# A change to a kernel

A Trainium2 kernel in raw Bass. Each change is traced through the code before it is run; then its result is given, and at the end why.

## The inputs

From the reference program:

~~~python
kernel_name = 'mk_gnn_preln_d4_gnn_r32_cd4fd2'
~~~

The reference program's inputs, by name, type and shape:

~~~text
x: float32 [3125, 64]
src: int32 [53125]
dst: int32 [53125]
edge_attr_64: float32 [53125, 64]
edge_weight: float32 [53125]
L1_gnn_W: float32 [64, 64]
L1_gnn_b: float32 [64]
L2_gnn_W_self: float32 [64, 64]
L2_gnn_W_neigh: float32 [64, 64]
L3_gnn_msg_W1: float32 [192, 128]
L3_gnn_msg_b1: float32 [128]
L3_gnn_msg_W2: float32 [128, 64]
L3_gnn_msg_b2: float32 [64]
L3_gnn_node_W1: float32 [128, 128]
L3_gnn_node_b1: float32 [128]
L3_gnn_node_W2: float32 [128, 64]
L3_gnn_node_b2: float32 [64]
L3_gnn_ln_scale: float32 [64]
L3_gnn_ln_offset: float32 [64]
~~~

## The kernel

This version passes the check below. Parts that the changes do not touch are left out, as marked.

~~~python
from contextlib import ExitStack
import concourse.bass as bass
from concourse import mybir
F32 = mybir.dt.float32
F16 = mybir.dt.float16
BF16 = mybir.dt.bfloat16
I32 = mybir.dt.int32
ALU = mybir.AluOpType
ACT = mybir.ActivationFunctionType
AX = mybir.AxisListType
N = 3125
E = 53125
D = 64
HID = 128
P = 128
NC = -(-N // P)
NPAD = NC * P
LASTN = N - (NC - 1) * P
T = -(-E // P)
FULL = E // P
TAIL = E - FULL * P
G = 4
Q = 4
IT = T // (G * Q)
ROUNDS = -(-NC // 4)
# ... lines 26 to 28 left out
W = 128
assert T == G * Q * IT
WIDE = -(-N // 16) * 16
LAST_ROWS = WIDE - (NC - 1) * P
PAIRS = T // 2
PW = 20
PC = NC * PW
PS = 8
ITB = PAIRS // PS
AW = N - 1 + PW
KC = 20
SUB, KS = 32, 6
SUBS = P // SUB
KD = SUBS * KS
TK = T + KC
# ... lines 44 to 46 left out
GW = 64
GROUPS = T // G
EARLY = 3 * 4 * P + 12
HALVES = (slice(0, 12), slice(12, NC))
PIECES = (slice(0, 7), slice(7, 13), slice(13, 19), slice(19, NC))
# ... lines 52 to 57 stand in the diff
NPASS = 7
def general_path(nc, sem, base_row, x, src, dst, edge_attr, edge_weight, w1, b1, w2s, w2n, mw1, mb1, mw2, mb2,
                 nw1, nb1, nw2, nb2, ln_scale, ln_offset, out):
    with ExitStack() as ctx:
        def sb(name, shape, dt=F32):
            return ctx.enter_context(nc.sbuf_tensor(name, shape, dt))
# ... lines 64 to 73 left out
        wcol = sb("general_wcol", [P, 4 * P])
        ident = sb("general_ident", [P, P])
# ... lines 76 to 81 left out
        w1_sb = sb("general_w1_sb", [D, D])
# ... lines 83 to 101 left out
        cur = sb("general_cur", [GP, NC, D])
        tmp = sb("general_tmp", [GP, NC, D])
        total = sb("general_total", [GP, NC, D])
        st_a = sb("general_st_a", [GP, NC])
        st_b = sb("general_st_b", [GP, NC])
# ... lines 107 to 113 left out
        acc_t = sb("general_acc_t", [D, N + W])
# ... lines 115 to 117 left out
        X = sb("general_X", [P, Q, G, 2 * D])
# ... lines 119 to 127 left out
        big = ctx.enter_context(nc.psum_tensor("general_big", [P, 4, 512], F32))
        seg = ctx.enter_context(nc.psum_tensor("general_seg", [P, 4, 512], F32))
        big_nodes = big[:, :, :].rearrange("p a b -> p (a b)")[0:GP, 0:NC * D].rearrange("p (c d) -> p c d", d=D)
# ... lines 131 to 134 left out
        gathered = [sem(f"gathered{q}") for q in range(Q)]
        idx_ready = [sem(f"idx_ready{q}") for q in range(Q)]
        onehot_ready = [sem(f"onehot_ready{q}") for q in range(Q)]
        seg_done = [sem(f"seg_done{q}") for q in range(Q)]
# ... lines 139 to 148 left out
        acc_step = sem("acc_step")
        dve_chain = sem("dve_chain")
# ... lines 151 to 156 left out
        ev = sem
        def on_sync(sp):
# ... lines 159 to 186 left out
            def l3_loads(it, q, base, edges):
# ... lines 188 to 199 left out
                _, nodes = nc.values_load_multi_w_load_instructions(
# ... lines 201 to 261 left out
        def on_scalar(act):
            for free in x_t_ready + hid_ready + msg_ready:
                act.sem_inc(free, 1)
            def copy_idx(n, g, it, q):
                act.wait_ge(seg_done[q], 1 + n)
                nc.scalar.copy(idx[:, q, :], src_i[:, bass.ds(it * (Q * G) + q * G, G)]).then_inc(idx_ready[q], 1)
# ... lines 268 to 318 left out
        def on_tensor(pe):
# ... lines 320 to 367 left out
            rows = lambda q, j: X[:, q, j, 0:D]
# ... lines 369 to 407 left out
            with pe.Fori(0, IT) as it:
                for s in range(Q + 3):
# ... lines 410 to 417 left out
                    if 1 <= s <= Q:
# ... lines 419 to 425 left out
                        for j in range(G):
                            op = nc.tensor.matmul(big[:, 2 + r, j * P:(j + 1) * P], prw[:, q, j, :],
                                                  onehot_t[:, q, j * P:(j + 1) * P], start=False, stop=True,
                                                  skip_group_check=True)
# ... lines 430 to 467 left out
        def on_vector(dve):
# ... lines 469 to 471 left out
            def link(op):
                links[0] += 1
                op.then_inc(dve_chain, 1)
                dve.wait_ge(dve_chain, links[0])
            def per_node(v):
                return v[:, :].rearrange("p (c a) -> p c a", a=1).broadcast_to([GP, NC, D])
# ... lines 478 to 496 left out
            def edge_pass(n, weighted=False, acc=acc_t, rows=D, l3=False):
                with dve.Fori(0, IT) as it:
# ... lines 499 to 512 left out
                    for q in range(Q):
                        base = it * (Q * G) + q * G
                        bank = q % 2 if l3 else q
                        _, nodes = nc.values_load_multi_w_load_instructions(
# ... lines 517 to 519 left out
                        for j in range(G):
                            dve.wait_ge(acc_step, Q * G + n * T + base + j)
                            window = acc[:, bass.ds(nodes[j], W)]
# ... lines 523 to 615 left out
def dense_path(nc, sem, base_row, pair_row, x, src, dst, edge_attr, edge_weight, w1, b1, w2s, w2n, mw1, mb1, mw2, mb2,
               nw1, nb1, nw2, nb2, ln_scale, ln_offset, out):
    with ExitStack() as ctx:
        def sb(name, shape, dt=F32):
            return ctx.enter_context(nc.sbuf_tensor(name, shape, dt))
# ... lines 621 to 624 left out
        A = sb("A", [P, NC, AW], F16)
        a_words = A[:, :, :].rearrange("p s d -> p (s d)").bitcast(F32)
        carved = {"prep": 0, "l3": 0}
        def carve(phase, n):
            at = carved[phase]
# ... lines 630 to 644 left out
        wcol = sb("wcol", [P, TK])
        ident = sb("ident", [P, P])
        iota_p = sb("iota_p", [P, 1])
        iota_8 = sb("iota_8", [P, P, 8], F16)
        iota_r = sb("iota_r", [P, PC], F16)
# ... lines 650 to 652 left out
        w1_sb = sb("w1_sb", [D, D])
# ... lines 654 to 656 left out
        cur = sb("cur", [P, NC, D])
        pair = sb("pair", [P, NC * 2 * D])
        acc_mem = sb("acc_mem", [P, (8 * PC + 2 * 8 * P + 4 * TK) // 2])
        st_a = sb("st_a", [P, NC])
        st_b = sb("st_b", [P, NC])
# ... lines 662 to 664 left out
        dinv0 = sb("dinv0", [P, NC])
        dinv0sq = sb("dinv0sq", [P, NC])
# ... lines 667 to 701 stand in the diff
        hot_d = cur_h[:, 0:SUB * KD].rearrange("p (v k) -> p v k", k=KD)
        iota_d = cur_h[:, SUB * KD:2 * SUB * KD].rearrange("p (v u k) -> p v u k", u=SUBS, k=KS)
        w_near = cur_h[:, 2 * SUB * KD:2 * SUB * KD + 4 * KD].bitcast(BF16).rearrange("p (t v) -> p t v", v=4)
        w_res = src_i[:, 0:T].bitcast(F32)
        X = carve("l3", Q * G * 2 * D).rearrange("p (q j d) -> p q j d", q=Q, j=G)
        onehot3 = carve("l3", Q * G * GW).rearrange("p (q j w) -> p q j w", q=Q, j=G)
# ... lines 708 to 726 left out
        nw2_sb = carve("l3", D)
        nb2_bc = carve("l3", D)
# ... lines 729 to 734 stand in the diff
        big_nodes = big[:, :, :].rearrange("p a b -> p (a b)")[:, 0:NC * D].rearrange("p (c d) -> p c d", d=D)
        banks = [big[:, b, :] for b in range(4)] + [seg[:, b, :] for b in range(4)]
# ... lines 737 to 740 left out
        lanes_ready, hot_r_ready = sem("lanes_ready"), sem("hot_r_ready")
        window_built, window_kept = sem("window_built"), sem("window_kept")
        hot_d_ready, hot_d_used = sem("hot_d_ready"), sem("hot_d_used")
        bases_loaded = sem("bases_loaded")
        gathered = [sem(f"gathered{q}") for q in range(Q)]
        idx_ready = [sem(f"idx_ready{q}") for q in range(Q)]
        onehot_ready = [sem(f"onehot_ready{q}") for q in range(Q)]
        seg_done = [sem(f"seg_done{q}") for q in range(Q)]
# ... lines 749 to 758 left out
        acc_step = sem("acc_step")
        dve_chain = sem("dve_chain")
# ... lines 761 to 764 left out
        ev = sem
        def round_nodes(n, k):
            return big[:, (n * ROUNDS + k) % 4, 0:4 * D].rearrange("p (c d) -> p c d", d=D)
        def per_node(v):
            return v[:, :].rearrange("p (c a) -> p c a", a=1).broadcast_to([P, NC, D])
        def load_nodes(eng, row, at, n, top):
            _, v = nc.values_load_multi_w_load_instructions(
                row[0:1, bass.ds(at, n)], engines=[eng.engine], min_val=0, max_val=top,
                skip_runtime_bounds_check_because="node or tile numbers, bounded where they were made")
            return v
# ... lines 775 to 800 left out
        def load_bases(act):
            act.wait_ge(pads, 4)
            for c in range(4):
                tiles = min(P, T - c * P)
# ... lines 805 to 813 left out
            nc.scalar.copy(st_d[:, 0:1], ones[:, :]).then_inc(fills, 1)
        def on_sync(sp):
            sp.wait_ge(ev("drel_t_ready"), 1)
            flat_t = drel_t.rearrange("p (c e) -> p c e", e=P)
            sp.dma_start(drel_flat[0:3 * P * P].rearrange("(c p e) -> p c e", p=P, e=P), flat_t[:, 0:3, :]).then_inc(drel_stored, 16)
# ... lines 819 to 827 stand in the diff
                         (mb1_sb, mb1.rearrange("(p a) -> p a", a=1)), (mw2_sb, mw2),
                         (nw1_ah[0:D, :], nw1[D:2 * D, :]), (nw1_ah[D:2 * D, :], nw1[0:D, :]),
# ... lines 830 to 841 left out
            def l3_loads(it, q, base, edges):
                sp.wait_ge(hid_done[q % 2], 1 + 2 * it + q // 2)
                if edges == G * P:
                    sp.dma_start(X[:, q, :, D:2 * D],
                                 edge_attr[bass.ds(base * P, G * P), :].rearrange("(j e) d -> e j d", e=P)).then_inc(edges_loaded[q], 16)
# ... lines 847 to 865 left out
            sp.dma_start(out[(NC - 1) * P:N, :], xs[0:LASTN, NC - 1, :]).then_inc(ev("out_stored"), 16)
            sp.wait_ge(ev("out_stored"), 48)
        def pad_edges(pool):
# ... lines 869 to 875 left out
            pool.memset(ident[:, :], 0.0).then_inc(ev("ident_cleared"), 1)
# ... lines 877 to 885 left out
            pool.memset(hot_l[:, 1, :, :], 0.0).then_inc(fills, 1)
        def on_gpsimd(pool):
            pool_links = [0]
            def pool_link(op):
                pool_links[0] += 1
                op.then_inc(pool_chain, 1)
# ... lines 892 to 900 stand in the diff
                            pool.indirect_dma_start(
                                out=rows[:, q, j, 0:D], out_offset=None, in_=table,
                                in_offset=bass.IndirectOffsetOnAxis(ap=idx[:, q, j:j + 1], axis=0)).then_inc(gathered[q], 16)
            def rows_summed(it, q):
                pool.wait_ge(seg_done[q], 1 + it)
# ... lines 906 to 910 left out
            pool.tensor_tensor(drel_t.rearrange("p (c e) -> p c e", e=P), dst_t.rearrange("p (c e) -> p c e", e=P),
                               group_base_f.rearrange("p (c a) -> p c a", a=1).broadcast_to([P, 4, P]),
                               ALU.subtract).then_inc(ev("drel_t_ready"), 1)
# ... lines 914 to 916 left out
            pool.tensor_tensor(total, xs[:, :, :], per_node(st_c), ALU.subtract).then_inc(ev("centred0"), 1)
# ... lines 918 to 921 left out
            pool.memset(A[:, :, N - PW:AW], 0.0).then_inc(ev("edges_cleared"), 1)
# ... lines 923 to 946 left out
        def steps(eng, stages):
            longest = max(lag for lag, _ in stages)
            peeled = -(-longest // Q)
            def one_step(it, s, first, last):
                for lag, f in stages:
                    if first <= s - lag < last:
                        f(it + (s - lag) // Q, (s - lag) % Q)
            for s in range(peeled * Q):
                one_step(0, s, 0, GROUPS)
            with eng.Fori(peeled, IT) as it:
                for s in range(Q):
                    one_step(it, s, -longest, Q)
            for s in range(longest):
                one_step(IT, s, -longest, 0)
        def copy_idx(it, q):
            nc.scalar.copy(idx[:, q, :], src_i[:, bass.ds(it * (Q * G) + q * G, G)]).then_inc(idx_ready[q], 1)
        def on_scalar(act):
# ... lines 964 to 979 left out
            def keep_windows(it, degrees):
                bases = load_nodes(act, pair_row, it * PS, PS, N - 1)
                for k in range(PS):
                    act.wait_ge(window_built, it * PS + (PS + 1 + k))
                    act.wait_ge(window_kept, it * PS + (k + 4))
                    nc.scalar.copy(A[:, :, bass.ds(bases[k], PW)],
                                   big[:, k % 4, 0:PC].rearrange("p (s d) -> p s d", d=PW)).then_inc(window_kept, 1)
                    if degrees and k == PS - 2:
                        act.wait_ge(hot_d_used, it)
                        nc.scalar.copy(deg[:, bass.ds(it - 1, 1), :], seg[:, 0:1, 0:4]).then_inc(ev("deg_kept"), 1)
# ... lines 990 to 993 left out
            nc.scalar.copy(src_i[:, :], banks[5][:, 0:TK]).then_inc(ev("src_kept"), 1)
            def copy_sums(n):
                for k in range(ROUNDS):
                    cols = min(4 * P, WIDE - 4 * k * P)
                    act.wait_ge(ev("sums_ps"), n * ROUNDS + k + 1)
                    if n * ROUNDS + k >= 2:
                        act.wait_ge(ev("sums_nodes"), n * ROUNDS + k - 1)
                    nc.scalar.copy(sums_t[:, k % 2, 0:cols], seg[:, 2 + k % 2, 0:cols]).then_inc(ev("sums_t"), 1)
# ... lines 1002 to 1004 left out
            for q in range(Q):
                copy_idx(0, q)
# ... lines 1007 to 1021 stand in the diff
                n = min(4, NC - 4 * k) * P
                act.wait_ge(ev("h_ps_L2"), k + 1)
                if k >= 2:
                    act.wait_ge(ev("turn2_used"), k - 1)
                nc.scalar.copy(turn2_ring[:, k % 2, 0:n], seg[:, k % 2, 0:n]).then_inc(ev("h_t_L2"), 1)
            for k in range(ROUNDS):
                n = min(4, NC - 4 * k) * P
                act.wait_ge(ev("h_ps_L3"), k + 1)
                nc.scalar.copy(h_t[:, 4 * k * P:4 * k * P + n], seg[D:2 * D, k % 4, 0:n]).then_inc(ev("h_t_L3"), 1)
            for k in range(ROUNDS):
                chunks = min(4, NC - 4 * k)
                act.wait_ge(ev("pr_ps"), k + 1)
                nc.scalar.copy(pr_sb[:, 4 * k:4 * k + chunks, :],
                               big[:, k % 4, 0:chunks * HID].rearrange("p (c h) -> p c h", h=HID)).then_inc(ev("pr_copied"), 1)
# ... lines 1036 to 1043 left out
            def copy_rows(it, q):
# ... lines 1045 to 1047 left out
                nc.scalar.copy(x_t[:, r, :], big[:, r, :]).then_inc(x_t_ready[r], 1)
            def hidden(it, q):
                r, k = q % 2, it * 2 + q // 2
                act.wait_ge(hid_done[r], k + 3)
                act.wait_ge(msg_done[r], k + 1)
                nc.scalar.activation(hid_t[:, r, :], big[:, 2 + r, :], ACT.Relu, bias=mb1_sb).then_inc(hid_ready[r], 1)
            def message(it, q):
# ... lines 1055 to 1063 stand in the diff
            for k in range(ROUNDS):
                n = min(4, NC - 4 * k) * P
                act.wait_ge(ev("y1_ps"), k + 1)
                if k >= 2:
                    act.wait_ge(ev("y1_used"), k - 1)
                nc.scalar.activation(y1_t[:, k % 2, 0:n], seg[:, k % 4, 0:n], ACT.Relu, bias=nb1_sb).then_inc(ev("y1_ready"), 1)
        def on_tensor(pe):
# ... lines 1071 to 1074 left out
            pe.sem_inc(window_built, PS)
# ... lines 1076 to 1126 left out
            pe.wait_ge(window_kept, PAIRS + 4)
            def dense_sums(n):
# ... lines 1129 to 1140 left out
                for k in range(ROUNDS):
# ... lines 1142 to 1144 left out
                    for s in range(NC):
                        if k == 0:
# ... lines 1147 to 1152 stand in the diff
                    if k:
                        turn_round(k - 1)
                turn_round(ROUNDS - 1)
            for n in range(3):
# ... lines 1157 to 1189 stand in the diff
            pe.wait_ge(ev("nb_ready"), 1)
            for k in range(ROUNDS + 1):
# ... lines 1192 to 1211 left out
            for k in range(ROUNDS):
# ... lines 1213 to 1215 left out
                for c in range(4 * k, min(4 * k + 4, NC)):
                    op = nc.tensor.matmul(big[:, k % 4, (c % 4) * HID:(c % 4 + 1) * HID], h_t[:, c * P:(c + 1) * P], mw1_r, start=True, stop=True)
                op.then_inc(ev("pr_ps"), 1)
            pe.wait_ge(ev("pr_copied"), ROUNDS)
            pe.wait_ge(ld_l3, 15 * 16)
# ... lines 1221 to 1227 stand in the diff
                    op = nc.tensor.transpose(big[:, r, j * P:(j + 1) * P], X[:, q, j, :], ident[:, :])
                op.then_inc(transposed[r], 1)
            def hidden_sums(it, q):
# ... lines 1231 to 1236 left out
                nc.tensor.matmul(big[:, 2 + r, :], prw[:, q, :], onehot_t[:, q, :], start=False, stop=True).then_inc(hid_done[r], 1)
            def message_sums(it, q):
# ... lines 1239 to 1242 left out
                for j in range(G):
                    op = nc.tensor.matmul(seg[:, 2 + r, j * D:(j + 1) * D], hid_t[:, r, j * P:(j + 1) * P],
                                          mw2_sb, start=False, stop=True, skip_group_check=True)
                op.then_inc(msg_done[r], 1)
# ... lines 1247 to 1260 stand in the diff
                    cols = slice(4 * k * P, 4 * k * P + n)
                    if k >= 4:
                        pe.wait_ge(ev("y1_ready"), k - 3)
                    nc.tensor.matmul(seg[:, k % 4, 0:n], nw1_ah, acc_mem[:, cols], start=True, stop=True).then_inc(ev("y1_ps"), 1)
# ... lines 1265 to 1270 left out
        def on_vector(dve):
            dve.sem_inc(acc_step, Q)
            links = [0]
            def link(op):
                links[0] += 1
                op.then_inc(dve_chain, 1)
                dve.wait_ge(dve_chain, links[0])
# ... lines 1278 to 1295 left out
            def split3(value, parts, rest):
                link(dve.tensor_copy(parts(0), value))
                link(dve.tensor_tensor(rest, value, parts(0), ALU.subtract))
                link(dve.tensor_copy(parts(1), rest))
# ... lines 1300 to 1306 stand in the diff
                        op = dve.tensor_scalar(onehot[:, q, j, :], iota_r[:, 0:GW], drel[:, bass.ds(t, 1)], wcol[:, bass.ds(t, 1)],
                                               ALU.is_equal, ALU.mult)
# ... lines 1309 to 1320 stand in the diff
                dve.tensor_scalar(onehot_t[:, q, :], drel_bc[:, q, :], iota_p[0:GW, 0:1], None, ALU.is_equal).then_inc(onehot_t_ready[q], 1)
            dve.wait_ge(ld_edges, 13 * 16)
# ... lines 1323 to 1328 left out
            dve.tensor_scalar(src_lo, raw_src, P - 1, None, ALU.bitwise_and).then_inc(ev("src_lo_ready"), 1)
            link(dve.tensor_scalar(src_hi, raw_src, 7, None, ALU.logical_shift_right))
            link(dve.scalar_tensor_tensor(key_rest, src_hi, float(PW), raw_dst, ALU.mult, ALU.add))
            dve.tensor_tensor(rows_of(key_r_t), rows_of(key_rest), per_tile(pair_base), ALU.subtract).then_inc(ev("key_r_t_ready"), 1)
            dve.wait_ge(ev("key_r_t_ready"), 1)
            link(dve.tensor_tensor(rows_of(key_rest), rows_of(raw_dst), per_tile(next_base), ALU.not_equal))
            dve.scalar_tensor_tensor(key_b_t, key_rest, float(NO_KEY), src_hi, ALU.mult, ALU.add).then_inc(ev("key_b_t_ready"), 1)
# ... lines 1336 to 1341 left out
            dve.tensor_scalar(st_c[:, :], st_a[:, :], 1.0 / D, None, ALU.mult).then_inc(ev("mean0_ready"), 1)
# ... lines 1343 to 1352 left out
            def same_as(out_, keys, lanes, wide):
                return dve.tensor_tensor(out_, keys.rearrange("p (a k) -> p a k", a=1).broadcast_to([P, lanes, wide]),
                                         iota_8[:, 0:lanes, 0:wide], ALU.is_equal)
            def window_hots(it, degrees):
                for h in range(2):
# ... lines 1358 to 1360 left out
                    for k in range(4 * h, 4 * h + 4):
# ... lines 1362 to 1365 left out
                        op.then_inc(hot_r_ready, 1)
                        if degrees and k == 2:
                            dve.wait_ge(ev("rel_ready"), it * SUBS)
                            dve.wait_ge(hot_d_used, it - 1)
                            dve.tensor_tensor(hot_d, rel.rearrange("p (a k) -> p a k", a=1).broadcast_to([P, SUB, KD]),
                                              iota_d.rearrange("p v u k -> p v (u k)"), ALU.is_equal).then_inc(hot_d_ready, 1)
# ... lines 1372 to 1385 left out
            link(dve.tensor_scalar(squared[:, 0, :], st_c[:, :], 1.0 / D, EPS, ALU.mult, ALU.add))
            link(dve.tensor_scalar(squared[:, 1, :], deg[:, :, 0], 1.0, None, ALU.max))
            link(dve.tensor_copy(rdeg[:, :], squared[:, 1, :]))
            link(dve.tensor_scalar(st_c[:, :], deg[:, :, 0], 0.0, None, ALU.is_gt))
# ... lines 1390 to 1402 stand in the diff
            link(dve.tensor_scalar(deg[:, :, 1], st_c[:, :], 1.0, None, ALU.add))
            link(dve.tensor_scalar(dinv1[:, :], deg[:, :, 1], 0.0, None, ALU.is_gt))
            link(dve.tensor_tensor(st_c[:, :], deg[:, :, 1], dinv1[:, :], ALU.mult))
            link(dve.tensor_tensor(st_c[:, :], st_c[:, :], dinv1[:, :], ALU.subtract))
# ... lines 1407 to 1409 left out
            for n in range(3):
                for k in range(ROUNDS):
                    cols = slice(4 * k, min(4 * k + 4, NC))
                    rows = slice(0, LAST_ROWS if k == ROUNDS - 1 else P)
                    wide = cols.stop - cols.start
                    sums = round_nodes(n, k)[rows, 0:wide, :]
# ... lines 1416 to 1426 left out
                    else:
                        dve.sem_inc(ev("sums_read"), 1)
                        link(dve.scalar_tensor_tensor(xs[:, cols, :], total[:, cols, :], 0.25, xs[:, cols, :], ALU.mult, ALU.add))
                        centre(cur[:, :, :], xs[:, :, :], hop, cols)
            invsqrt()
            link(dve.tensor_tensor(st_b[:, :], st_b[:, :], dinv1[:, :], ALU.mult))
            for cols in HALVES:
# ... lines 1434 to 1442 stand in the diff
                conv = cur[:, cols, :]
                link(dve.tensor_tensor(conv, big_nodes[:, cols, :], per_node(dinv1)[:, cols, :], ALU.mult))
                link(dve.tensor_tensor(conv, conv, per_feature(b1_bc[:, :])[:, cols, :], ALU.add))
                link(dve.scalar_tensor_tensor(xs[:, cols, :], conv, 0.0, xs[:, cols, :], ALU.max, ALU.add))
# ... lines 1447 to 1453 left out
            for k in range(ROUNDS):
                cols = slice(4 * k, min(4 * k + 4, NC))
                rows = slice(0, LAST_ROWS if k == ROUNDS - 1 else P)
# ... lines 1457 to 1476 left out
            link(dve.memset(mb2_sum, 0.0))
            link(dve.memset(ones_bf, 1.0))
# ... lines 1479 to 1485 stand in the diff
                dve.wait_ge(ev("y1_used"), min(2 * m + 2, ROUNDS))
                link(dve.tensor_tensor(nb[:, cols, :], big_nodes[:, cols, :], per_feature(nb2_bc)[:, cols, :], ALU.add))
                centre(cur[:, :, :], nb, scratch, cols)
                link(dve.tensor_tensor(cur[:, cols, :], cur[:, cols, :], per_feature(scale_bc)[:, cols, :], ALU.mult))
            invsqrt()
            for cols in HALVES:
                link(dve.tensor_tensor(cur[:, cols, :], cur[:, cols, :], per_node(st_b)[:, cols, :], ALU.mult))
                dve.tensor_tensor(xs[:, cols, :], xs[:, cols, :], cur[:, cols, :], ALU.add).then_inc(ev("out_ready"), 1)
        return {'load_edges': load_edges, 'load_bases': load_bases, 'pad_edges': pad_edges, 'early_done': early_done, 'sync': on_sync, 'gpsimd': on_gpsimd, 'scalar': on_scalar, 'tensor': on_tensor, 'vector': on_vector}
def build(nc, *args):
    dst = args[2]
    with ExitStack() as ctx:
# ... lines 1498 to 1503 left out
        pair_row = ctx.enter_context(nc.sbuf_tensor("pair_row", [1, PAIRS], I32))
        crowded = ctx.enter_context(nc.sbuf_tensor("crowded", [1, 1], I32))
        base_loaded, base_steps, crowded_ready = sem("base_loaded"), sem("base_steps"), sem("crowded_ready")
        with nc.sbuf_tensor("early_loads", [P, EARLY], F32), \
                nc.sbuf_tensor("tile_block", [1, T], I32) as tile_block, nc.sbuf_tensor("same", [1, 4, T], F32) as same:
# ... lines 1509 to 1512 left out
        def is_crowded(eng):
            eng.wait_ge(crowded_ready, 1)
            _, v = nc.values_load_multi_w_load_instructions(
# ... lines 1516 to 1519 left out
        def _(sp):
# ... lines 1521 to 1530 left out
        def _(pool):
# ... lines 1532 to 1538 left out
        def _(act):
# ... lines 1540 to 1546 left out
        def _(pe):
# ... lines 1548 to 1553 left out
        def _(dve):
# ... lines 1555 to 1597 left out
~~~

## The check

Each version is built for the chip and then run in the instruction-level simulator with its race detector on. The run must end, and the outputs must be finite and agree with the reference within bounds. A version can fail by a data race, a semaphore race, a deadlock, NaN or inf, wrong values, a read of memory that it has not written, or a refusal by the build. The simulator fills memory that was never written with NaN and refuses most reads of bytes that still belong to an earlier tile.

## Change 1, to the kernel above

~~~diff
--- before.py
+++ after.py
@@ -52,6 +52,14 @@
 BANKS = tuple(slice(4 * k, min(4 * k + 4, NC)) for k in range(ROUNDS))
 THR = SUBS * NC
 FILLS = 9
+IT1 = 12
+NB = (T - IT1 * Q * G) // (2 * PS)
+T1 = IT1 * Q * G
+SC = PS * PW
+SS = 16
+KEYS = 3224
+SUMS1 = Q * IT1 + PS * NB
+assert NB == IT1 + 2 and NB % 2 == 0
 assert PAIRS == PS * ITB and AW % 2 == 0 and AW >= WIDE and THR >= NC
 GP = 125
 PASS_DEG, PASS_L0, PASS_L1, PASS_L2, PASS_L3 = 0, 1, 4, 5, 6
@@ -667,35 +675,35 @@
         dinv1 = sb("dinv1", [P, NC])
         rdeg = sb("rdeg", [P, NC])
         idx = sb("idx", [P, Q, G], I32)
-        key_r, dst_c = (pair[:, k * TK:(k + 1) * TK] for k in range(2))
-        small = pair[:, 2 * TK:NC * D].bitcast(F16)
-        key_l = small[:, 0:T]
-        key_b = small[:, T:T + PAIRS]
-        hot_b = small[:, T + PAIRS:T + PAIRS + 2 * NC * 4].rearrange("p (h v k) -> p h v k", h=2, k=4)
-        rel = small[:, T + PAIRS + 2 * NC * 4:T + PAIRS + 2 * NC * 4 + KD]
-        first_row = pair[0:1, NC * D - THR:NC * D].bitcast(I32)
-        assert T + PAIRS + 2 * NC * 4 + KD <= 2 * (NC * D - 2 * TK - THR)
+        dst_c = pair[:, 0:TK]
+        w_parts = pair[:, TK:3 * TK].bitcast(BF16).rearrange("p (t v) -> p t v", v=4)
+        small = pair[:, 3 * TK:NC * D].bitcast(F16)
+        key_b = small[:, 0:PAIRS]
+        hot_b = small[:, PAIRS:PAIRS + 2 * NC * 4].rearrange("p (h v k) -> p h v k", h=2, k=4)
+        rel = small[:, PAIRS + 2 * NC * 4:PAIRS + 2 * NC * 4 + KD]
+        assert PAIRS + 2 * NC * 4 + KD <= 2 * (NC * D - 3 * TK)
+        squared, roots, roots_step = (pair[:, TK + 2 * NC * i:TK + 2 * NC * (i + 1)].rearrange("p (k c) -> p k c", k=2)
+                                      for i in range(3))
         total = pair[:, NC * D:2 * NC * D].rearrange("p (c d) -> p c d", d=D)
         hop = pair[:, 0:NC * D].rearrange("p (c d) -> p c d", d=D)
         rows1 = pair[:, 0:Q * G * D].rearrange("p (q j d) -> p q j d", q=Q, j=G)
         onehot1 = pair[:, Q * G * D:Q * G * (D + GW)].rearrange("p (q j w) -> p q j w", q=Q, j=G)
-        turn1 = pair[0:D, Q * G * (D + GW):Q * G * (D + GW) + 2 * 4 * P].rearrange("p (r e) -> p r e", r=2)
         h_nb = pair[:, :].rearrange("p (c d) -> p c d", d=2 * D)
         nb = h_nb[:, :, 0:D]
         hs = h_nb[:, :, D:2 * D]
         acc_h = acc_mem[:, :].bitcast(F16)
         hot_l_at = 8 * PC
-        w_parts_at = hot_l_at + 2 * 8 * P
         hot_r = acc_h[:, 0:hot_l_at].rearrange("p (t c) -> p t c", t=8)
-        hot_l = acc_h[:, hot_l_at:w_parts_at].rearrange("p (h v k) -> p h v k", h=2, k=8)
-        w_parts = acc_mem[:, :].bitcast(BF16)[:, w_parts_at:w_parts_at + 4 * TK].rearrange("p (t v) -> p t v", v=4)
+        keys_at = hot_l_at + 2 * 8 * P
+        hot_l = acc_h[:, hot_l_at:keys_at].rearrange("p (h v k) -> p h v k", h=2, k=8)
+        first_row = acc_mem[0:1, keys_at // 2:keys_at // 2 + THR].bitcast(I32)
+        key_r = acc_mem[:, KEYS:KEYS + TK]
+        key_l = acc_h[:, 2 * (KEYS + TK):2 * (KEYS + TK) + T]
+        assert keys_at // 2 + THR <= KEYS and N + GW <= KEYS
         half = NC * 2 * D
         x_parts = [m.bitcast(F16)[:, 0:half].rearrange("p (s k d) -> p s k d", k=2, d=D)
                    for m in (acc_mem[:, 0:half // 2], pair[:, 0:half // 2])]
         sums_t = acc_mem[:, half // 2:half // 2 + 2 * 4 * P].rearrange("p (r e) -> p r e", r=2)
-        stats_at = w_parts_at // 2
-        squared, roots, roots_step = (acc_mem[:, stats_at + 2 * NC * i:stats_at + 2 * NC * (i + 1)].rearrange("p (k c) -> p k c", k=2)
-                                      for i in range(3))
         acc_t = acc_mem[0:D, :]
         h_t = acc_mem[D:2 * D, 0:NPAD]
         cur_h = cur[:, :, :].rearrange("p c d -> p (c d)").bitcast(F16)
@@ -729,6 +737,21 @@
         scale_bc = carve("l3", D)
         offset_bc = carve("l3", D)
         turn2_ring = acc_mem[:, 0:2 * 4 * P].rearrange("p (r e) -> p r e", r=2)
+        spilled_words = a_words[:, SS * AW // 2:]
+        spill = nc.dram_tensor("spilled_adjacency", [P, NC - SS, AW], F16, kind="Internal").ap()
+        place = [0]
+        def carve1(n):
+            at = place[0]
+            place[0] = at + n
+            assert at + n <= (NC - SS) * AW // 2
+            return spilled_words[:, at:at + n]
+        stage1 = carve1(2 * NC * SC).rearrange("p (b s c) -> p b s c", b=2, s=NC)
+        lanes1 = carve1(4 * P).bitcast(F16).rearrange("p (v k) -> p v k", k=8)
+        hot_l1 = carve1(2 * 2 * 4 * P).bitcast(F16).rearrange("p (h m v k) -> p h m v k", h=2, m=2, k=8)
+        hot_r1 = carve1(8 * PC // 2).bitcast(BF16).rearrange("p (t c) -> p t c", t=8)
+        scale1 = carve1(T)
+        mantissa = carve1(T)
+        mantissa_hi, mantissa_lo = (carve1(T // 2).bitcast(F16) for _ in range(2))
         scratch = a_words[:, NC * AW // 2 - NC * D:NC * AW // 2].rearrange("p (c d) -> p c d", d=D)
         big = ctx.enter_context(nc.psum_tensor("big", [P, 4, 512], F32))
         seg = ctx.enter_context(nc.psum_tensor("seg", [P, 4, 512], F32))
@@ -819,9 +842,16 @@
             sp.dma_start(drel_flat[3 * P * P:T * P].rearrange("(p e) -> p e", e=P), flat_t[0:T - 3 * P, 3, :]).then_inc(drel_stored, 16)
             sp.wait_ge(fills, FILLS)
             sp.dma_start(pr_table[NPAD:NPAD + GW, :], ident[0:GW, :]).then_inc(ev("pr_stored"), 16)
+            sp.wait_ge(window_kept, PAIRS + 4)
+            sp.dma_start(spill, A[:, SS:NC, :]).then_inc(ev("spilled"), 16)
             for k, cols in enumerate(HALVES):
                 sp.wait_ge(table_ready, k + 1)
                 sp.dma_start(table_nodes[:, cols, :], cur[:, cols, :]).then_inc(table_stored, 16)
+            sp.wait_ge(ev("applied"), NB)
+            sp.wait_ge(ev("spilled"), 16)
+            for k in range(ROUNDS):
+                cols = slice(4 * k * P, min(4 * (k + 1) * P, WIDE))
+                sp.dma_start(A[:, SS:NC, cols], spill[:, :, cols]).then_inc(ev("reloaded"), 16)
             sp.wait_ge(ev("adjacency_over"), 1)
             sp.dma_start(mw1_r, mw1[D:2 * D, :]).then_inc(ev("mw1_r_loaded"), 16)
             for a, b in ((mw1_se[0:D, :], mw1[0:D, :]), (mw1_se[D:2 * D, :], mw1[2 * D:3 * D, :]),
@@ -892,9 +922,9 @@
                 pool.wait_ge(pool_chain, pool_links[0])
             def gathers(g, rows, slot_free):
                 pool.wait_ge(table_stored, 32 * (g + 1))
-                with pool.Fori(0, IT) as it:
+                with pool.Fori(0, (IT1, IT)[g]) as it:
                     for q in range(Q):
-                        pool.wait_ge(idx_ready[q], g * IT + it + 1)
+                        pool.wait_ge(idx_ready[q], g * IT1 + it + 1)
                         slot_free(it, q)
                         pool.sem_inc(gathers_begun, 1)
                         for j in range(G):
@@ -1007,15 +1037,34 @@
             for k in range(ROUNDS):
                 n = min(4, NC - 4 * k) * P
                 act.wait_ge(ev("conv1_ps"), k + 1)
-                if k >= 2:
-                    act.wait_ge(ev("turn1_used"), k - 1)
-                nc.scalar.copy(turn1[:, k % 2, 0:n], seg[0:D, k % 2, 0:n]).then_inc(ev("conv1_t"), 1)
-            with act.Fori(1, IT) as it:
-                for q in range(Q):
-                    act.wait_ge(seg_done[q], 1 + it)
-                    copy_idx(it, q)
+                nc.scalar.copy(acc_t[:, 4 * k * P:4 * k * P + n], seg[0:D, k % 2, 0:n]).then_inc(ev("conv1_t"), 1)
+            def next_idx1(it, q):
+                act.wait_ge(seg_done[q], 1 + it)
+                copy_idx(it, q)
+            def keep_block(b, buf, more):
+                if not (isinstance(b, int) and b < 2):
+                    act.wait_ge(ev("applied"), b - 1)
+                for k in range(PS):
+                    act.wait_ge(window_built, b * PS + (ITB * PS + PS + 1 + k))
+                    nc.scalar.copy(stage1[:, buf, :, k * PW:(k + 1) * PW],
+                                   big[:, k % 4, 0:PC].rearrange("p (s d) -> p s d", d=PW)).then_inc(window_kept, 1)
+                    if k % 2:
+                        more(b, k // 2)
+            def idx_behind(b, q):
+                if q:
+                    if not (isinstance(b, int) and (b < 2 or b - 1 >= IT1)):
+                        next_idx1(b - 1, q - 1)
+                elif not (isinstance(b, int) and b < 3):
+                    next_idx1(b - 2, Q - 1)
+            for b in range(4):
+                keep_block(b, b % 2, idx_behind)
+            with act.Fori(2, NB // 2 - 1) as bb:
+                for u in range(2):
+                    keep_block(bb * 2 + u, u, idx_behind)
+            for b in range(NB - 2, NB):
+                keep_block(b, b % 2, idx_behind)
             for q in range(Q):
-                act.wait_ge(seg_done[q], 1 + IT)
+                act.wait_ge(seg_done[q], 1 + IT1)
                 copy_idx(0, q)
             copy_sums(3)
             for k in range(ROUNDS):
@@ -1055,9 +1104,9 @@
                 r, k = q % 2, it * 2 + q // 2
                 act.wait_ge(msg_done[r], k + 2)
                 if q >= 2:
-                    act.wait_ge(seg_done[q - 2], 2 + IT + it)
+                    act.wait_ge(seg_done[q - 2], 2 + IT1 + it)
                 else:
-                    act.wait_ge(seg_done[q + 2], 1 + IT + it)
+                    act.wait_ge(seg_done[q + 2], 1 + IT1 + it)
                 nc.scalar.activation(msg[:, r, :, :], seg[:, 2 + r, 0:G * D].rearrange("p (j d) -> p j d", d=D),
                                      ACT.Relu).then_inc(msg_ready[r], 1)
             steps(act, [(0, next_idx), (3, copy_rows), (4, hidden), (5, message)])
@@ -1147,6 +1196,8 @@
                             for i, piece in enumerate(pieces):
                                 if s == piece.start:
                                     pe.wait_ge(ev("parts_ready"), earlier + i + 1)
+                        if n == 3 and s == SS:
+                            pe.wait_ge(ev("reloaded"), 16 * (k + 1))
                         op = nc.tensor.matmul(seg[:, 2 + k % 2, 0:cols], parts[:, s, :, :], A[:, s, 4 * k * P:4 * k * P + cols],
                                               start=(s == 0), stop=(s == NC - 1))
                     op.then_inc(ev("sums_ps"), 1)
@@ -1157,33 +1208,60 @@
                 dense_sums(n)
             pe.wait_ge(ev("conv1_in"), 1)
             pe.wait_ge(ev("src_kept"), 1)
-            for k in range(ROUNDS + 1):
-                if k < ROUNDS:
-                    if k >= 2:
-                        pe.wait_ge(ev("conv1_t"), k - 1)
-                    for c in range(4 * k, min(4 * k + 4, NC)):
-                        op = nc.tensor.transpose(seg[0:D, k % 2, (c % 4) * P:(c % 4 + 1) * P], cur[:, c, :], ident[:, :])
-                    op.then_inc(ev("conv1_ps"), 1)
-                if k >= 1:
-                    pe.wait_ge(ev("conv1_t"), k)
-                    for c in range(4 * k - 4, min(4 * k, NC)):
-                        op = nc.tensor.matmul(big_nodes[:, c, :], turn1[:, (k - 1) % 2, (c % 4) * P:(c % 4 + 1) * P], w1_sb[:, :],
-                                              start=(c % 8 == 0), stop=True, skip_group_check=True)
-                    op.then_inc(ev("turn1_used"), 1)
-            pe.wait_ge(ev("turn1_used"), ROUNDS)
-            with pe.Fori(0, IT) as it:
-                for q in range(Q):
-                    pe.wait_ge(gathered[q], (it + 1) * (16 * G))
-                    pe.wait_ge(onehot_ready[q], it + 1)
-                    pe.wait_ge(acc_step, it * Q + q + 1)
-                    for j in range(G):
-                        op = nc.tensor.matmul(seg[0:D, q, 0:GW], rows1[:, q, j, :], onehot1[:, q, j, :],
-                                              start=(j == 0), stop=(j == G - 1))
-                    op.then_inc(seg_done[q], 1)
-            pe.wait_ge(acc_step, Q + GROUPS)
+            for k in range(ROUNDS):
+                if k >= 2:
+                    pe.wait_ge(ev("conv1_t"), k - 1)
+                for c in range(4 * k, min(4 * k + 4, NC)):
+                    op = nc.tensor.transpose(seg[0:D, k % 2, (c % 4) * P:(c % 4 + 1) * P], cur[:, c, :], ident[:, :])
+                op.then_inc(ev("conv1_ps"), 1)
+            pe.wait_ge(ev("conv1_t"), ROUNDS)
+            def weigh_pairs(b, q):
+                it = b + ITB
+                for k in (2 * q, 2 * q + 1):
+                    h = k // 4
+                    if k % 4 == 0:
+                        pe.wait_ge(lanes_ready, it * 2 + (h + 1))
+                    pe.wait_ge(hot_r_ready, it * PS + (k + 1))
+                    pe.wait_ge(window_kept, it * PS + (k + 1))
+                    for j in range(2):
+                        for m in range(2):
+                            op = nc.tensor.matmul(big[:, k % 4, 0:PC], hot_l1[:, h, m, :, (2 * k + j) % 8], hot_r1[:, 2 * (k % 4) + j, :],
+                                                  start=(j == 0 and m == 0), stop=(j == 1 and m == 1))
+                    op.then_inc(window_built, 1)
+            def apply_block(b, buf, q):
+                if q == 0:
+                    pe.wait_ge(window_kept, (b + ITB) * PS + (PS + 4))
+                    if not (isinstance(b, int) and b == 0):
+                        pe.wait_ge(acc_step, b * 12 - 11)
+                for s in range(PIECES[q].start, PIECES[q].stop):
+                    op = nc.tensor.matmul(seg[0:D, 2 + buf, 0:SC], cur[:, s, :], stage1[:, buf, s, :],
+                                          start=(s == 0), stop=(s == NC - 1))
+                if q == Q - 1:
+                    op.then_inc(ev("applied"), 1)
+            def group_sums(it, q):
+                pe.wait_ge(gathered[q], (it + 1) * (16 * G))
+                pe.wait_ge(onehot_ready[q], it + 1)
+                pe.wait_ge(acc_step, it * 12 + (1 + (2, 3, 8, 13)[q]))
+                for j in range(G):
+                    op = nc.tensor.matmul(seg[0:D, q % 2, 0:GW], rows1[:, q, j, :], onehot1[:, q, j, :],
+                                          start=(j == 0), stop=(j == G - 1))
+                op.then_inc(seg_done[q], 1)
+            for q in range(Q):
+                weigh_pairs(0, q)
+            for q in range(Q):
+                weigh_pairs(1, q)
+                apply_block(0, 0, q)
+            with pe.Fori(1, NB // 2) as bb:
+                for u in range(2):
+                    for q in range(Q):
+                        weigh_pairs(bb * 2 + u, q)
+                        apply_block(bb * 2 + (u - 1), (u + 1) % 2, q)
+                        group_sums(bb * 2 + (u - 2), q)
+            for q in range(Q):
+                apply_block(NB - 1, (NB - 1) % 2, q)
+            pe.wait_ge(acc_step, Q + SUMS1)
             for c in range(NC):
-                op = nc.tensor.matmul(big_nodes[:, c, :], acc_t[:, c * P:(c + 1) * P], w1_sb[:, :], start=False, stop=True,
-                                      skip_group_check=True)
+                op = nc.tensor.matmul(big_nodes[:, c, :], acc_t[:, c * P:(c + 1) * P], w1_sb[:, :], start=True, stop=True)
                 if c % 8 == 7 or c == NC - 1:
                     op.then_inc(ev("conv1_out"), 1)
             dense_sums(3)
@@ -1221,7 +1299,7 @@
             pe.wait_ge(ev("mb2_ready"), 1)
             def turn_rows(it, q):
                 r, k = q % 2, it * 2 + q // 2
-                pe.wait_ge(gathered[q], (it + (IT + 1)) * (16 * G))
+                pe.wait_ge(gathered[q], (it + (IT1 + 1)) * (16 * G))
                 pe.wait_ge(edges_loaded[q], (it + 1) * 16)
                 pe.wait_ge(x_t_ready[r], k + 1)
                 for j in range(G):
@@ -1247,14 +1325,14 @@
             def window_sums(it, q):
                 r, k = q % 2, it * 2 + q // 2
                 pe.wait_ge(msg_ready[r], k + 2)
-                pe.wait_ge(onehot_ready[q], it + (IT + 1))
-                pe.wait_ge(acc_step, it * Q + (Q + GROUPS + q - 1))
+                pe.wait_ge(onehot_ready[q], it + (IT1 + 1))
+                pe.wait_ge(acc_step, it * Q + (Q + SUMS1 + q - 1))
                 for j in range(G):
                     op = nc.tensor.matmul(seg[0:D, r, 0:GW], msg[:, r, j, :], onehot3[:, q, j, :],
                                           start=(j == 0), stop=(j == G - 1))
                 op.then_inc(seg_done[q], 1)
             steps(pe, [(0, turn_rows), (1, hidden_sums), (2, message_sums), (3, window_sums)])
-            pe.wait_ge(acc_step, Q + 2 * GROUPS)
+            pe.wait_ge(acc_step, Q + SUMS1 + GROUPS)
             for k in range(ROUNDS + 1):
                 if k < ROUNDS:
                     n = min(4, NC - 4 * k) * P
@@ -1300,7 +1378,7 @@
                 link(dve.tensor_tensor(rest, rest, parts(1), ALU.subtract))
                 link(dve.tensor_copy(parts(2), rest))
             def one_hots(n, onehot, weighted, it, q):
-                dve.wait_ge(seg_done[q], it + (1 + n * IT))
+                dve.wait_ge(seg_done[q], it + (1 + n * IT1))
                 for j in range(G):
                     t = it * (Q * G) + (q * G + j)
                     if weighted:
@@ -1309,12 +1387,52 @@
                     else:
                         op = dve.tensor_scalar(onehot[:, q, j, :], iota_r[:, 0:GW], drel[:, bass.ds(t, 1)], None, ALU.is_equal)
                 op.then_inc(onehot_ready[q], 1)
-            def add_window(n, bank, it, q):
+            def add_window(n, bank, it, q, steps_done):
                 node = load_nodes(dve, base_row, it * (Q * G) + q * G, 1, N - 1)[0]
-                dve.wait_ge(seg_done[q], it + (2 + n * IT))
-                dve.wait_ge(acc_step, it * Q + (Q + n * GROUPS + q))
+                dve.wait_ge(seg_done[q], it + (2 + n * IT1))
+                dve.wait_ge(acc_step, steps_done)
                 window = acc_t[:, bass.ds(node, GW)]
                 dve.tensor_tensor(window, window, seg[0:D, bank, 0:GW], ALU.add).then_inc(acc_step, 1)
+            def weighted_lanes(b, h):
+                it = b + ITB
+                tiles = bass.ds(b * (2 * PS) + (T1 + 8 * h), 8)
+                dve.wait_ge(window_built, it * PS + (5 + 4 * h))
+                link(same_as(lanes1, key_l[:, tiles], P, 8))
+                for m, part in enumerate((mantissa_hi, mantissa_lo)):
+                    op = dve.tensor_tensor(hot_l1[:, h, m, :, :], lanes1,
+                                           part[:, tiles].rearrange("p (a k) -> p a k", a=1).broadcast_to([P, P, 8]), ALU.mult)
+                op.then_inc(lanes_ready, 1)
+            def weighted_hots(b, q):
+                it = b + ITB
+                for k in (2 * q, 2 * q + 1):
+                    dve.wait_ge(window_built, it * PS + (k + 5))
+                    for j in range(2):
+                        t = b * (2 * PS) + (T1 + 2 * k + j)
+                        op = dve.tensor_scalar(hot_r1[:, 2 * (k % 4) + j, :], iota_r[:, :], key_r[:, bass.ds(t, 1)],
+                                               scale1[:, bass.ds(t, 1)], ALU.is_equal, ALU.mult)
+                    op.then_inc(hot_r_ready, 1)
+            def add_pairs(b, buf, half, steps_done):
+                nodes = load_nodes(dve, pair_row, b * PS + (T1 // 2 + 4 * half), 4, N - 1)
+                dve.wait_ge(ev("applied"), b + 1)
+                for i in range(4):
+                    k = 4 * half + i
+                    dve.wait_ge(acc_step, steps_done + i)
+                    window = acc_t[:, bass.ds(nodes[i], PW)]
+                    dve.tensor_tensor(window, window, seg[0:D, 2 + buf, k * PW:(k + 1) * PW], ALU.add).then_inc(acc_step, 1)
+            def block_step(b, buf, hots, rows, sums, added):
+                for q in range(Q):
+                    if hots and q % 2 == 0:
+                        weighted_lanes(b, q // 2)
+                    if hots:
+                        weighted_hots(b, q)
+                    if rows:
+                        one_hots(0, onehot1, True, b - 2, q)
+                    at = b * 12 - 23 + (0, 1, 2, 7)[q]
+                    if sums(q):
+                        group = (b - 2, q - 3) if q == 3 else (b - 3, q + 1)
+                        add_window(0, group[1] % 2, group[0], group[1], at)
+                    if added and q >= 2:
+                        add_pairs(b - 2, buf, q - 2, at + 1)
             def receivers(it, q):
                 dve.wait_ge(hid_done[q % 2], 1 + 2 * it + q // 2)
                 dve.wait_ge(drel_loaded[q], (it + 1) * 16)
@@ -1390,13 +1508,13 @@
             invsqrt(roots, squared, roots_step)
             link(dve.tensor_tensor(dinv0[:, :], roots[:, 1, :], st_c[:, :], ALU.mult))
             link(dve.tensor_tensor(st_b[:, :], roots[:, 0, :], dinv0[:, :], ALU.mult))
+            link(dve.tensor_copy(st_a[:, :], roots[:, 0, :]))
             dve.wait_ge(window_built, PAIRS + PS)
             for cols in PIECES:
                 link(dve.scalar_tensor_tensor(cur[:, cols, :], total[:, cols, :], 0.0, per_node(st_b)[:, cols, :], ALU.max, ALU.mult))
                 split_features(0, cur[:, cols, :], hop[:, cols, :], cols)
                 dve.sem_inc(ev("parts_ready"), 1)
-            link(dve.tensor_copy(st_b[:, :], roots[:, 0, :]))
-            link(dve.scalar_tensor_tensor(total, total, 0.0, per_node(st_b), ALU.max, ALU.mult))
+            link(dve.scalar_tensor_tensor(total, total, 0.0, per_node(st_a), ALU.max, ALU.mult))
             link(dve.tensor_tensor(dinv0sq[:, :], dinv0[:, :], dinv0[:, :], ALU.mult))
             link(dve.reciprocal(rdeg[:, :], rdeg[:, :]))
             link(dve.tensor_reduce(st_c[:, :], deg[:, :, 1:4], AX.X, ALU.add))
@@ -1434,9 +1552,27 @@
                 dve.scalar_tensor_tensor(cur[:, cols, :], cur[:, cols, :], 0.0, per_node(st_b)[:, cols, :],
                                          ALU.max, ALU.mult).then_inc(table_ready, 1)
             dve.wait_ge(table_ready, 2)
-            link(dve.memset(acc_t, 0.0))
             dve.sem_inc(ev("conv1_in"), 1)
-            steps(dve, [(0, lambda it, q: one_hots(0, onehot1, True, it, q)), (4, lambda it, q: add_window(0, q, it, q))])
+            dve.wait_ge(ev("spilled"), 16)
+            dve.wait_ge(ev("sums_ps"), 3 * ROUNDS)
+            weights = wcol[:, 0:T].bitcast(I32)
+            dve.tensor_scalar(scale1.bitcast(I32), weights, -(1 << 23), None, ALU.bitwise_and)
+            link(dve.tensor_scalar(mantissa.bitcast(I32), weights, (1 << 23) - 1, 137 << 23, ALU.bitwise_and, ALU.bitwise_or))
+            link(dve.tensor_scalar(scale1, scale1, 1.0 / 1024, None, ALU.mult))
+            link(dve.tensor_copy(mantissa_hi, mantissa))
+            link(dve.tensor_tensor(mantissa_lo, mantissa, mantissa_hi, ALU.subtract))
+            no, yes = (lambda q: False), (lambda q: True)
+            for b in range(2):
+                block_step(b, b % 2, True, False, no, False)
+            dve.wait_ge(ev("conv1_t"), ROUNDS)
+            block_step(2, 0, True, True, lambda q: q == 3, True)
+            block_step(3, 1, True, True, yes, True)
+            with dve.Fori(2, NB // 2) as bb:
+                for u in range(2):
+                    block_step(bb * 2 + u, u, True, True, yes, True)
+            block_step(NB, 0, False, False, lambda q: q < 3, True)
+            for half in range(2):
+                add_pairs(NB - 1, 1, half, (NB + 1) * 12 - 23 - 1 + 4 * half)
             dve.wait_ge(table_stored, 32)
             for m, cols in enumerate(bank_cols):
                 dve.wait_ge(ev("conv1_out"), m + 1)
@@ -1479,7 +1615,7 @@
             for k in range(3):
                 link(dve.tensor_copy(mb2_sum[32 * k:32 * k + 1, :], mb2_parts[32 * k:32 * k + 1, k, :]))
             dve.sem_inc(ev("mb2_ready"), 1)
-            steps(dve, [(0, receivers), (0, lambda it, q: one_hots(1, onehot3, False, it, q)), (4, lambda it, q: add_window(1, q % 2, it, q))])
+            steps(dve, [(0, receivers), (0, lambda it, q: one_hots(1, onehot3, False, it, q)), (4, lambda it, q: add_window(1, q % 2, it, q, it * Q + (Q + SUMS1 + q)))])
             link(dve.tensor_tensor(xs[:, :, :], xs[:, :, :], hs, ALU.add))
             link(dve.tensor_tensor(xs[:, :, :], xs[:, :, :], per_feature(offset_bc), ALU.add))
             for m, cols in enumerate(bank_cols):
~~~

### Trace

1. Inventory, in diff order.
 - Constants: T=416, IT1=12, T1=192, NB=14, SC=160, SS=16, KEYS=3224, SUMS1=48+112=160.
 - `pair` and `acc_mem` carving: `w_parts`, `squared/roots` move into `pair`; `first_row`, `key_r`, `key_l` move into `acc_mem`.
 - New DRAM `spill`; `carve1` buffers over A rows 16..24.
 - SP: spill store, then seven reloads on `reloaded`.
 - Pool: gather trip counts and `idx_ready` bases.
 - ACT: transposes copied to `acc_t`, `keep_block`, `next_idx1`, and new L3 bases.
 - PE: `reloaded` wait, `weigh_pairs`, `apply_block`, `group_sums`, final w1 product with start=True.
 - DVE: `weighted_lanes`, `weighted_hots`, `add_pairs`, `block_step`, moved `st_a` copy, mantissa split, new `steps_done` values.

2. Do the carved sizes fit? `w_parts` takes pair words 436..1308, which is 1744 bf16 = 4*436. `small` has 584 halves and needs 208+200+24=432. In `acc_mem` (3896 words), `first_row` is 3024..3124, `key_r` 3224..3660 and `key_l` ends at word 3868. A window at node 3124 of width 64 ends at 3188, below 3224, so `acc_t` sums miss the keys. `carve1` adds 8000+512+2048+2000+416+416+208+208=13808 words against 9*3144/2=14148. Everything fits.

3. Are the square roots lost when `hop` overwrites them? `roots` is at pair words 486..536, inside `hop`. `dinv0`, `st_b` and now `st_a` are taken before the PIECES loop writes `hop`, and `total` reads `st_a` afterwards. The printed readers close this; lines 1407-1409 are left out.

4. Is `acc_t` written before windows are added? ACT copies 512 columns for k=0..5 and 128 for k=6, covering 0..3200. DVE waits `conv1_t` >= ROUNDS before the first add. The removed memset is replaced by the self term, and the final product uses start=True once per 64-column output, so no accumulation is needed there.

5. Is the A tail free when the carved buffers are written? DVE waits `spilled` >= 16 and `sums_ps` >= 21, so the spill has landed and PE has ended its three sums. ACT writes `stage1` only after `window_built` passes 216, which needs PE to consume new DVE hots; it is ordered behind both waits.

6. Window ring. `window_built` starts at 8 and stands at 216 after 208 pairs; `window_kept` stands at 212. Block 0, k=0: PE waits kept >= 209, builds to 217, ACT waits 217 and brings kept to 213. Block 13 ends at kept 324; `apply_block(13)` waits 39*8+12=324. `weighted_hots` for k waits it*8+k+5, exactly the building of pair k-4. `weighted_lanes(b,1)` waits it*8+9, pair 0 of this block, whose hots and lanes were issued before. No hang here.

7. Numbers. The mantissa lies in [1024, 2048), split into fp16 high and low parts, and the scale is a signed power of two over 1024, exact in bf16 over the ordinary range. A zero weight gives scale 0. The product restores the weight closely. The matmul has fp16 stationary and bf16 moving operands; the Trainium skill does not say that this pair is refused.

8. `acc_step`, first trips. It starts at Q=4 by `dve.sem_inc(acc_step, Q)`, and each add gives 1. In `block_step`, `at = b * 12 - 23 + (0, 1, 2, 7)[q]`.
 - b=2: q=2 has no window. `add_pairs(0)` half 0 waits 24-21+1=4, then 5, 6, 7; the count becomes 8. q=3 adds group (0,0) at 8, then half 1 waits 9..12; the count is 13.
 - b=3: q=0 at=13, q=1 at=14, q=2 at=15 then pairs 16..19, q=3 at=20 then pairs 21..24; the count is 25. Each later step adds 12.

9. Middle trip, b=8: q=0 starts at 73. The actual count is 4 plus groups through (5,0), which is 21, plus blocks 0..5, which is 48: 73. It agrees. PE: `group_sums(it, 3)` waits it*12+14, for it=5 that is 74, the state after group (5,1) is added at b=8, q=0. The slot reuse q%2 is right.

10. Last trip of the looped part is b=13, ending at 13*12-11=145. Count: 4 + 45 groups (0,0)..(11,0) + 96 pairs = 145. It agrees.

11. The tail: `block_step(NB, 0, False, False, lambda q: q < 3, True)`, b=14.
 - q=0: at=145, group (11,1), count 146.
 - q=1: at=146, group (11,2), count 147.
 - q=2: at=147, group (11,3), count 148; `add_pairs(12)` half 0 waits 148..151, count 152.
 - q=3: `sums(3)` is False, so no window is added. at=14*12-23+7=152, yet the call is still `add_pairs(b - 2, buf, q - 2, at + 1)`, steps_done=153.
 Its first line in the loop is `dve.wait_ge(acc_step, steps_done + i)` with i=0: wait for 153 while the count is 152.

12. Can something else supply the missing one? In the printed dense path `acc_step` is raised only by DVE: the initial Q, `add_window` and `add_pairs`. All 48 groups are already in, plus 96+4 pairs, plus 4: 152. The next increment on DVE stands behind this wait. The following call starts at `(NB + 1) * 12 - 23 - 1`=156, the value four adds after 152, so it drops the phantom window that the q=3 call still counts. PE's total `Q + SUMS1`=164 = 156+8 likewise leaves no spare increment. Is b=2, with its skipped windows, a counterexample? No: there the initial Q=4 makes up the offset, and q=3 does add its window.

13. Is this point reached? PE's `apply_block(13)` waits acc_step 145, and the last `group_sums` waits 146, met at b=14 q=0. `applied` for block 12 is signalled in the loop at bb=6, u=1. So DVE reaches the wait, and PE then stops at `pe.wait_ge(acc_step, Q + SUMS1)`.

14. Remaining place: seven reloads share `reloaded`, and PE waits 16*(k+1) with later reloads in flight. The Trainium skill's page on DMA bandwidth and descriptors warns that such a count can be filled by a later DMA's engines before the earlier one has landed. This is a real hazard, but `dense_sums(3)` stands after PE's wait for 164, so it is not met.

15. Weighing. The DVE wait for 153 at a count of 152 is fixed arithmetic on every schedule and comes before the `reloaded` waits, which are only possible trouble. The forecast is a hang: DVE stops inside the second half of block 12 in the tail step, PE behind it, and the run never ends.

Verdict before the run: it deadlocks (chance of passing: 3 in 100).

### Result

The version failed with a data race.

~~~text
RaceCondition: Single-core race (core 0)
READ(A) without proper synchronization with prior op WRITE(A) which is DVE instruction #1041, but this READ is only synchronized with DVE instructions through #1039.
Prior Instruction I-9277 : DVE TensorTensor out=[dt.float16@A_set+66304:[[78600, 128], [1, 1024]]] in=[dt.float16@acc_mem_set:R[DVE_tmp_9284][[7792, 128], [0, 128], [1, 8]], dt.float16@iota_8_set:[[1024, 128], [1, 1024]]] op=AluOpType.is_equal  update:S[dve_chain]++1
Current Instruction I-9287 : DVE TensorTensor out=[dt.float16@A_set+67328:[[78600, 128], [1, 1024]]] in=[dt.float16@A_set+66304:[[78600, 128], [1, 1024]], dt.float16@A_set:R[DVE_tmp_9292][[78600, 128], [0, 128], [1, 8]]] op=AluOpType.mult 
~~~

## Trying a fix

DVE reads `lanes1` (A_set+66304) in I-9287 before write I-9277, DVE #1041, is ordered; synchronization reaches only #1039. `weighted_lanes` uses `link`, which waits for a Python count fixed when the body is built. `block_step` now runs it inside `dve.Fori(2, NB // 2)`: 20 increments against 4 counted, so repeated trips, and every later link, wait too low. The mask needs a semaphore counted by block and half, `b * 2 + (h + 1)`.

Two faults stand behind it. At b=14, q=3 no window is added, yet `add_pairs` waits 153 at 152; only there must the extra one go, since b=2, q=2 needs it. The `reloaded` waits can be filled by later DMAs; SP must await each before issuing the next.

~~~diff
--- before.py
+++ after.py
@@ -853,4 +853,5 @@
                 cols = slice(4 * k * P, min(4 * (k + 1) * P, WIDE))
                 sp.dma_start(A[:, SS:NC, cols], spill[:, :, cols]).then_inc(ev("reloaded"), 16)
+                sp.wait_ge(ev("reloaded"), 16 * (k + 1))
             sp.wait_ge(ev("adjacency_over"), 1)
             sp.dma_start(mw1_r, mw1[D:2 * D, :]).then_inc(ev("mw1_r_loaded"), 16)
@@ -1398,5 +1399,6 @@
                 tiles = bass.ds(b * (2 * PS) + (T1 + 8 * h), 8)
                 dve.wait_ge(window_built, it * PS + (5 + 4 * h))
-                link(same_as(lanes1, key_l[:, tiles], P, 8))
+                same_as(lanes1, key_l[:, tiles], P, 8).then_inc(ev("lanes_built"), 1)
+                dve.wait_ge(ev("lanes_built"), b * 2 + (h + 1))
                 for m, part in enumerate((mantissa_hi, mantissa_lo)):
                     op = dve.tensor_tensor(hot_l1[:, h, m, :, :], lanes1,
@@ -1433,5 +1435,5 @@
                         add_window(0, group[1] % 2, group[0], group[1], at)
                     if added and q >= 2:
-                        add_pairs(b - 2, buf, q - 2, at + 1)
+                        add_pairs(b - 2, buf, q - 2, at + (1 if hots or sums(q) else 0))
             def receivers(it, q):
                 dve.wait_ge(hid_done[q % 2], 1 + 2 * it + q // 2)
~~~

Each mask write raises the new count once, to exactly the awaited value, ending at 28 after 14 blocks, and `dve_chain` again matches its Python count. The tail waits 152 to 155, then 156 onward, and PE gets 164. SP's waits order every later reload behind the counted one. The cost is one more semaphore and SP's wait between reloads. Left-out lines, or a fault in the level 3 phase that the early stop hid, remain the risk; a pass is likelier than not. Chance of passing: 77 in 100.

The patched version passed the check.

The run confirms that the patched version meets every wait that it executed and passes the detector; it was not run on a chip. The lane wait cures the reported race. The tail and reload hunks were not tested alone. Awaiting each reload on SP closes the shared count but gives up overlap between reloads, so it orders more than needed. "SP must await each" is too strong: a semaphore per reload would also serve.

## Why change 1 failed

The wait that `link` emits has a constant target, which the semaphore has already reached on a later trip, so there it orders nothing. Before the change the printed `link` calls stood in straight-line code. By the Trainium skill's page on VectorE perf modes, the DRAIN after each op does not make a same-engine read after write safe; a semaphore does. Damage from this pair on a chip is not settled: the page measured a stale tail of about 32 columns and a stale scalar, while this reader starts at the head of 1024.

The trace in hindsight. Step 6 stopped short: its counts are right. It said the "hots and lanes were issued before" and tested the lane waits only for a hang; no step opened `link(same_as(lanes1, ...))`. The printed `links[0] += 1` and `dve.wait_ge(dve_chain, links[0])`, set against the new `dve.Fori`, show a wait that does not grow with the trips. The other helpers called in that loop use semaphore targets built from `b` or `it`.

The arithmetic in steps 8 to 12 recounts correctly: 152 reached, 153 awaited in the tail. That fault is real in the code but was not reached, because the race comes at an earlier trip. In the patched version the wait is 152. Step 15 erred in ranking it first.

Step 14's shared `reloaded` semaphore was also a true hazard: an increment of a later reload was ordered neither after PE's wait nor after the increments that the wait counted. The failing version never reached it, and in the patched version SP's wait puts each later reload behind the counted ones.

To carry over. When a change puts a helper that waits on a Python-side counter inside a device loop such as `Fori`, compare the constant wait with the semaphore's value on the second trip and after the loop, and test every wait for ordering as well as for hang.
